# A change to a kernel

A Trainium2 kernel in Tile for eight cores. Each change is traced through the code before it is run; then its result is given, and at the end why.

## The reference

~~~python
import numpy as np
import jax
import jax.numpy as jnp
def _softmax(x, axis=-1):
    return jax.nn.softmax(x, axis=axis)
def _gelu(x):
    return jax.nn.gelu(x, approximate=True)
def _silu(x):
    return jax.nn.silu(x)
def _sigmoid(x):
    return jax.nn.sigmoid(x)
def _layernorm(x, axis=-1, eps=1e-5):
    m = jnp.mean(x, axis=axis, keepdims=True)
    v = jnp.var(x, axis=axis, keepdims=True)
    return (x - m) / jnp.sqrt(v + eps)
def _scatter_add(tgt, idx, src, axis=0):
    return tgt.at[idx].add(src)
def _segment_sum(src, seg, n):
    return jax.ops.segment_sum(src, seg, n)
kernel_name = 'mk_adj_resnorm_d1_adj_512_9267eb'
def setup_float32(seed: int = 0):
    np.random.seed(seed)
    _w = jnp.asarray
    def _rec_inputs():
        import jax
        import jax.numpy as jnp
        _gk = jax.random.key(0)
        x = -0.0002928 + 1 * jax.random.normal(jax.random.fold_in(_gk, 1), (16, 1024, 512), jnp.float32)
        _w = (1.0 + jnp.arange(1024, dtype=jnp.float32)) ** -0.5
        _w = _w / _w.mean()
        _pij = jnp.clip(0.00390625 * _w[:, None] * _w[None, :], 0.0, 1.0)
        _a = jax.random.uniform(jax.random.fold_in(_gk, 2), (1024, 1024)) < _pij
        _af = _a.astype(jnp.float32)
        adj = _af
        return x, adj
    x, adj = _rec_inputs()
    def _L0_gnn_setup():
        import jax, jax.numpy as jnp
        import numpy as np
        B, N, D, H = (4, 2048, 512, 8)
        HD = D // H
        key = jax.random.key(0)
        ks = jax.random.split(key, 10)
        x = jax.random.normal(ks[0], (B, N, D), dtype=jnp.float32)
        adj = (jax.random.uniform(ks[1], (N, N)) < 0.1).astype(jnp.float32)
        s = 1.0 / np.sqrt(D)
        Wq = jax.random.normal(ks[2], (D, D), dtype=jnp.float32) * s
        Wk = jax.random.normal(ks[3], (D, D), dtype=jnp.float32) * s
        Wv = jax.random.normal(ks[4], (D, D), dtype=jnp.float32) * s
        Wo = jax.random.normal(ks[5], (D, D), dtype=jnp.float32) * s
        bq = jnp.zeros((D,), jnp.float32)
        bk = jnp.zeros((D,), jnp.float32)
        bv = jnp.zeros((D,), jnp.float32)
        bo = jnp.zeros((D,), jnp.float32)
        return {'x': x, 'adj': adj, 'Wq': Wq, 'bq': bq, 'Wk': Wk, 'bk': bk, 'Wv': Wv, 'bv': bv, 'Wo': Wo, 'bo': bo}
    _L0_gnn_all = _L0_gnn_setup()
    _L0_gnn_in = {k: v for k, v in _L0_gnn_all.items() if k in ('Wq', 'bq', 'Wk', 'bk', 'Wv', 'bv', 'Wo', 'bo', )}
    del _L0_gnn_all
    return {
        "x": x,
        "adj": adj,
        "L0_gnn_Wq": _L0_gnn_in["Wq"],
        "L0_gnn_bq": _L0_gnn_in["bq"],
        "L0_gnn_Wk": _L0_gnn_in["Wk"],
        "L0_gnn_bk": _L0_gnn_in["bk"],
        "L0_gnn_Wv": _L0_gnn_in["Wv"],
        "L0_gnn_bv": _L0_gnn_in["bv"],
        "L0_gnn_Wo": _L0_gnn_in["Wo"],
        "L0_gnn_bo": _L0_gnn_in["bo"],
    }
def reference_float32(x, adj, L0_gnn_Wq, L0_gnn_bq, L0_gnn_Wk, L0_gnn_bk, L0_gnn_Wv, L0_gnn_bv, L0_gnn_Wo, L0_gnn_bo):
    import jax
    import jax.numpy as jnp
    def _L0_gnn_ref(x, adj, Wq, bq, Wk, bk, Wv, bv, Wo, bo):
        import jax, jax.numpy as jnp
        import numpy as np
        B, N, D, H = (4, 2048, 512, 8)
        HD = D // H
        b, n, d = x.shape
        q = (x @ Wq + bq).reshape(b, n, H, HD)
        k = (x @ Wk + bk).reshape(b, n, H, HD)
        v = (x @ Wv + bv).reshape(b, n, H, HD)
        scores = jnp.einsum('bqhd,bkhd->bhqk', q, k) / jnp.sqrt(jnp.float32(HD))
        scores = scores + (1.0 - adj)[None, None, :, :] * -1000000000.0
        attn = jax.nn.softmax(scores, axis=-1)
        out = jnp.einsum('bhqk,bkhd->bqhd', attn, v).reshape(b, n, d)
        return out @ Wo + bo
    x = _layernorm(x + _L0_gnn_ref(x, adj, L0_gnn_Wq, L0_gnn_bq, L0_gnn_Wk, L0_gnn_bk, L0_gnn_Wv, L0_gnn_bv, L0_gnn_Wo, L0_gnn_bo), axis=-1)
    return x
def setup_inputs():
    return {k: jnp.asarray(v).astype(jnp.bfloat16) for k, v in setup_float32(0).items()}
def reference(**inputs):
    out = reference_float32(**{k: v.astype(jnp.float32) for k, v in inputs.items()})
    return jax.tree.map(lambda v: v.astype(jnp.bfloat16), out)
~~~

## The kernel

This version passes the check below.

~~~python
import concourse.bass as bass
import concourse.tile as tile
from concourse import mybir
from concourse.kernels.custom_comms.operand import get_peer_info
from concourse.libnrt import PhysicalAddress, logical_to_physical_core_id
BF = mybir.dt.bfloat16
F32 = mybir.dt.float32
ALU = mybir.AluOpType
AF = mybir.ActivationFunctionType
ET = mybir.EngineType
N, D, H, HD = 1024, 512, 8, 64
NB = 2
KT = N // 128
BIG = 3.0e38
TINY = 1.0e-30
EPS = 1e-5
def input_shard_spec():
    return {"x": (("core_a", "core_b", "hbm"), None, None)}
def kernel(tc: tile.TileContext, ins: dict, outs: list) -> None:
    nc = tc.nc
    out = outs[0]
    x = ins["x"]
    stage_dram = nc.dram_tensor("stage_dram", [16, 8, 128, D], BF, kind="Internal")
    groups = [list(range(8))]
    pid = nc.sync.partition_id()
    from contextlib import ExitStack
    with ExitStack() as es:
        P = lambda **k: es.enter_context(tc.tile_pool(**k))
        const = P(name="const", bufs=1)
        qk = P(name="qk", bufs=1)
        pp = P(name="pp", bufs=10)
        work = P(name="work", bufs=3)
        sps = P(name="sps", bufs=3, space=bass.MemoryType.PSUM)
        mps = P(name="mps", bufs=2, space=bass.MemoryType.PSUM)
        W = {}
        for n in ("Wk", "Wq", "Wv", "Wo"):
            W[n] = const.tile([128, 4, D], BF, name=n)
        xT = [const.tile([128, 4, N], BF, name=f"xT{b}") for b in range(NB)]
        xb = [const.tile([128, KT, D], BF, name=f"xb{b}") for b in range(NB)]
        mask = const.tile([128, KT, N], BF, name="mask")
        bqk = const.tile([128, 3, 4], BF, name="bqk")
        bo_r = const.tile([1, D], BF, name="bo_r")
        ident = const.tile([128, 128], BF, name="ident")
        ones_r = const.tile([1, 128], BF, name="ones_r")
        def wload(eng, n):
            eng.dma_start(out=W[n][:], in_=ins["L0_gnn_" + n][:, :].rearrange("(c p) n -> p c n", p=128))
        wload(nc.scalar, "Wk")
        wload(nc.scalar, "Wq")
        for hh in range(2):
            nc.sync.dma_start_transpose(out=xT[0][:, :, hh * 512:(hh + 1) * 512], in_=x[0, hh * 512:(hh + 1) * 512, :])
        wload(nc.scalar, "Wv")
        for hh in range(2):
            nc.sync.dma_start_transpose(out=mask[:, :, hh * 512:(hh + 1) * 512], in_=ins["adj"][hh * 512:(hh + 1) * 512, :])
        nc.sync.dma_start_transpose(out=xT[1][:], in_=x[1, :, :])
        with nc.allow_non_contiguous_dma(reason="bias columns"):
            for i, n in enumerate(("bq", "bk", "bv")):
                nc.gpsimd.dma_start(out=bqk[:, i, :], in_=ins["L0_gnn_" + n][:].rearrange("(c p) -> p c", p=128))
        nc.gpsimd.dma_start(out=bo_r[:], in_=ins["L0_gnn_bo"][:].unsqueeze(0))
        wload(nc.gpsimd, "Wo")
        for b in range(NB):
            nc.gpsimd.dma_start(out=xb[b][:], in_=x[b, :, :].rearrange("(t p) d -> p t d", p=128))
        bqk_f = const.tile([128, 3, 4], F32, name="bqk_f")
        nc.vector.tensor_copy(bqk_f[:], bqk[:])
        nc.gpsimd.memset(ones_r[:], 1.0)
        mhalf = const.tile([128, 1], F32, name="mhalf")
        nc.gpsimd.memset(mhalf[:], -0.5)
        nc.gpsimd.memset(ident[:], 0.0)
        nc.gpsimd.affine_select(out=ident[:], in_=ident[:], pattern=[[-1, 128]], compare_op=ALU.not_equal,
                                fill=1.0, base=0, channel_multiplier=1)
        V = [const.tile([128, KT, H, 65], BF, name=f"V{b}") for b in range(NB)]
        for b in range(NB):
            nc.gpsimd.memset(V[b][:, :, :, 64:65], 1.0)
        rz_all = const.tile([128, 16, 2, 4], F32, name="rz_all")
        for hh in range(2):
            nc.vector.tensor_scalar(mask[:, :, hh * 512:(hh + 1) * 512], mask[:, :, hh * 512:(hh + 1) * 512],
                                    BIG, TINY, op0=ALU.mult, op1=ALU.max)
        qT, kT = {}, {}
        def proj_qk(kind, b, p, h):
            store, w, bi = (qT, "Wq", 0) if kind == "q" else (kT, "Wk", 1)
            if (b, p) not in store:
                store[(b, p)] = qk.tile([128, N], BF, name=f"{kind}T{p}", tag=f"{kind}T{p}", bufs=2 if p < 2 else 1)
            t = store[(b, p)]
            ps = mps.tile([128, 512], F32, name="m", tag="m")
            for c in range(4):
                nc.tensor.matmul(ps[:], lhsT=W[w][:, c, p * 128:(p + 1) * 128], rhs=xT[b][:, c, h * 512:(h + 1) * 512],
                                 start=c == 0, stop=c == 3)
            nc.vector.tensor_scalar(t[:, h * 512:(h + 1) * 512], ps[:], bqk_f[:, bi, p:p + 1], None, op0=ALU.add)
        def proj_v(b, kt):
            ps = mps.tile([128, 512], F32, name="m", tag="m")
            for c in range(4):
                nc.tensor.matmul(ps[:], lhsT=xT[b][:, c, kt * 128:(kt + 1) * 128], rhs=W["Wv"][:, c, :],
                                 start=c == 0, stop=c == 3)
            nc.scalar.activation(V[b][:, kt, :, 0:64], ps[:].rearrange("p (h d) -> p h d", h=H), AF.Copy)
        cB = const.tile([128, D], BF, name="cB")
        def bias_row():
            ps = mps.tile([128, 512], F32, name="m", tag="m")
            for c in range(4):
                nc.tensor.matmul(ps[0:1, :], lhsT=bqk[:, 2, c:c + 1], rhs=W["Wo"][:, c, :], start=c == 0, stop=c == 3)
            crow = const.tile([1, D], BF, name="crow")
            nc.vector.tensor_tensor(crow[:], ps[0:1, :], bo_r[:], op=ALU.add)
            ps2 = mps.tile([128, 512], F32, name="m", tag="m")
            nc.tensor.matmul(ps2[:], lhsT=ones_r[:], rhs=crow[:], start=True, stop=True)
            nc.vector.tensor_copy(cB[:], ps2[:])
            for b in range(NB):
                nc.gpsimd.tensor_tensor(xb[b][:], xb[b][:], cB[:].unsqueeze(1).to_broadcast([128, KT, D]), op=ALU.add)
        chunks = [(0, 0), (0, 1), (1, 0), (1, 1)]
        ptiles = {}
        attn = {}
        def scores(s, us):
            b, hh = chunks[s // 4]
            p = s % 4
            q0 = hh * 512
            sp = []
            for u in us:
                ps = sps.tile([128, 2, 512], F32, name="s", tag="s")
                for h in range(2):
                    nc.tensor.matmul(ps[:, h, :], lhsT=kT[(b, p)][h * 64:(h + 1) * 64, u * 128:(u + 1) * 128],
                                     rhs=qT[(b, p)][h * 64:(h + 1) * 64, q0:q0 + 512], start=True, stop=True)
                sp.append(ps)
            for u, ps in zip(us, sp):
                if u % 2 == 0:
                    ptiles[(s, u // 2)] = pp.tile([128, 2, 2, 512], BF, name="pt", tag="pt")
                pt = ptiles[(s, u // 2)]
                nc.scalar.activation(pt[:, u % 2, :, :], ps[:], AF.Exp, scale=0.125)
                if u % 2 == 1:
                    m = mask[:, u - 1:u + 1, q0:q0 + 512].unsqueeze(2).to_broadcast([128, 2, 2, 512])
                    nc.vector.tensor_tensor(pt[:], pt[:], m, op=ALU.min)
        def av(s, half):
            b, hh = chunks[s // 4]
            p = s % 4
            ps = mps.tile([128, 2, 2, 65], F32, name="m", tag="m")
            for j in range(2):
                qt = half * 2 + j
                for h in range(2):
                    for kt in range(KT):
                        nc.tensor.matmul(ps[:, j, h, :], lhsT=ptiles[(s, kt // 2)][:, kt % 2, h, qt * 128:(qt + 1) * 128],
                                         rhs=V[b][:, kt, 2 * p + h, :], start=kt == 0, stop=kt == KT - 1)
            c = s // 4
            for j in range(2):
                qt = half * 2 + j
                if p == 0:
                    attn[(c, qt)] = work.tile([128, D], BF, name=f"at{qt}", tag=f"at{qt}", bufs=2)
            if p == 0 and half == 0:
                pass
            rz = rz_all[:, s, half, :].rearrange("p (j h) -> p j h", j=2)
            nc.vector.reciprocal(rz, ps[:, :, :, 64])
            for j in range(2):
                qt = half * 2 + j
                nc.vector.tensor_tensor(attn[(c, qt)][:, p * 128:(p + 1) * 128].rearrange("p (h d) -> p h d", h=2),
                                        ps[:, j, :, 0:64], rz[:, j, :].unsqueeze(2).to_broadcast([128, 2, 64]), op=ALU.mult)
        def oproj(c, qt, send):
            b, hh = chunks[c]
            at = attn.pop((c, qt))
            tp = mps.tile([128, 4, 128], BF, name="m", tag="m")
            for p in range(4):
                nc.tensor.transpose(tp[:, p, :], at[:, p * 128:(p + 1) * 128], ident[:])
            aT = work.tile([128, 4, 128], BF, name="aT", tag="aT")
            nc.scalar.activation(aT[:], tp[:], AF.Copy)
            ps = mps.tile([128, 512], F32, name="m", tag="m")
            for p in range(4):
                nc.tensor.matmul(ps[:], lhsT=aT[:, p, :], rhs=W["Wo"][:, p, :], start=p == 0, stop=p == 3)
            y = work.tile([128, D], F32, name="y", tag="y")
            nc.vector.tensor_tensor(y[:], ps[:], xb[b][:, hh * 4 + qt, :], op=ALU.add)
            st = work.tile([128, 6], F32, name="st", tag="st")
            nc.vector.bn_stats(st[:], y[:])
            mv = work.tile([128, 2], F32, name="mv", tag="mv")
            nc.vector.bn_aggr(mv[:], st[:])
            rs = work.tile([128, 2], F32, name="rs", tag="rs")
            nc.gpsimd.tensor_scalar_add(mv[:, 1:2], mv[:, 1:2], EPS)
            nc.gpsimd.tensor_tensor(rs[:, 0:1], mv[:, 1:2], mhalf[:], op=ALU.pow)
            nc.vector.scalar_tensor_tensor(rs[:, 1:2], mv[:, 0:1], -1.0, rs[:, 0:1], op0=ALU.mult, op1=ALU.mult)
            o = work.tile([128, D], BF, name="o", tag="o", bufs=4)
            nc.scalar.activation(o[:], y[:], AF.Identity, scale=rs[:, 0:1], bias=rs[:, 1:2])
            send(c * 4 + qt, o)
        with tc.collective(replica_groups=groups, shared_outs=[stage_dram[:, :, :, :]], sems=4) as cc:
            def send(i, o):
                b, t = i // 8, i % 8
                nc.sync.dma_start(out=out[b, t * 128:(t + 1) * 128, :], in_=o[:])
                for arm in tc.SwitchCoreId([ET.Pool], n=256):
                    r = arm.logical % 8
                    phys0 = logical_to_physical_core_id(arm.logical - r, arm.node_id_4)
                    dst = PhysicalAddress.from_phys(phys0, node_id=arm.node_id_4)
                    if r:
                        info = get_peer_info(arm.pa, dst)
                        cc.remote_dma(stage_dram[i, r, :, :], o[:], remote_sem=cc.sems[i // 4], pid=info.peer_pid,
                                      routing_id=info.peer_routing_id, dma_engine_mask=info.peer_dma_mask)
                    else:
                        if i == 0:
                            cc.wait_entry_barrier(synchronizes=[stage_dram[:, :, :, :]])
                        if i % 4 == 3:
                            tot = 0
                            for rr in range(1, 8):
                                src = PhysicalAddress.from_phys(
                                    logical_to_physical_core_id(arm.logical + rr, arm.node_id_4), node_id=arm.node_id_4)
                                tot += bin(get_peer_info(src, arm.pa).peer_dma_mask).count("1")
                            cc.wait_inc(cc.sems[i // 4], 4 * tot, acquire=[stage_dram[i - 3:i + 1, :, :, :]])
                if i % 4 == 3:
                    for ii in range(i - 3, i + 1):
                        t = ii % 8
                        for bb in (b,):
                            dst = out[:, t * 128:(t + 1) * 128, :].rearrange("(r b) p d -> b p r d", b=2)[bb][:, 1:8, :]
                            src = stage_dram[ii, 1:8, :, :].rearrange("r p d -> p r d")
                            nc.sync.dma_start(out=dst, in_=src, cond=pid == 0)
            fill = {s: [] for s in range(17)}
            Q = lambda b, p, h: (lambda: proj_qk("q", b, p, h))
            K = lambda b, p: [lambda: proj_qk("k", b, p, 0), lambda: proj_qk("k", b, p, 1)]
            VV = lambda b, ks: [(lambda kt=kt: proj_v(b, kt)) for kt in ks]
            O = lambda c, qs: [(lambda qt=qt: oproj(c, qt, send)) for qt in qs]
            fill[0] = K(0, 1) + [Q(0, 1, 0)] + VV(0, range(8))
            fill[1] = K(0, 2) + [Q(0, 2, 0)] + K(0, 3)
            fill[2] = [Q(0, 3, 0), bias_row, Q(0, 0, 1), Q(0, 1, 1)] + K(1, 0)
            fill[3] = [Q(0, 2, 1), Q(0, 3, 1)] + K(1, 1)
            fill[4] = O(0, [0, 1]) + [Q(1, 0, 0)]
            fill[5] = O(0, [2, 3]) + VV(1, [0, 1])
            fill[6] = VV(1, [2, 3, 4])
            fill[7] = VV(1, [5, 6, 7]) + [Q(1, 1, 0)]
            fill[8] = K(1, 2) + [Q(1, 2, 0)] + O(1, [0, 1])
            fill[9] = K(1, 3) + [Q(1, 3, 0)] + O(1, [2, 3])
            fill[10] = [Q(1, 0, 1), Q(1, 1, 1)]
            fill[11] = [Q(1, 2, 1), Q(1, 3, 1)]
            fill[12] = O(2, [0, 1])
            fill[13] = O(2, [2, 3])
            for s in range(1, 16):
                fill[s] = [lambda s=s: av(s - 1, 0), lambda s=s: av(s - 1, 1)] + fill[s]
            with tc.manual_schedule(engines={ET.PE}):
                for f in K(0, 0) + [Q(0, 0, 0)]:
                    f()
                for s in range(16):
                    bursts = [[0, 1, 2], [3, 4, 5], [6, 7]]
                    fl = fill[s]
                    for i, us in enumerate(bursts):
                        scores(s, us)
                        lo, hi = len(fl) * i // 3, len(fl) * (i + 1) // 3
                        for f in fl[lo:hi]:
                            f()
                av(15, 0)
                av(15, 1)
                for f in O(3, range(4)):
                    f()
~~~

## The check

Each version is built for the chip and then run in the instruction-level simulator with its race detector on. The run must end, and the outputs must be finite and agree with the reference within bounds. A version can fail by a data race, a semaphore race, a deadlock, NaN or inf, wrong values, a read of memory that it has not written, or a refusal by the build. The simulator fills memory that was never written with NaN and refuses most reads of bytes that still belong to an earlier tile. Tile gives a tile its slot at its first write; tiles of one tag take their slots in the order in which the code first writes them, while other ready work may be reordered; a deadlock over slots is found when the kernel is built.

## Change 1, to the kernel above

~~~diff
--- before.py
+++ after.py
@@ -42,25 +42,29 @@
         bo_r = const.tile([1, D], BF, name="bo_r")
         ident = const.tile([128, 128], BF, name="ident")
         ones_r = const.tile([1, 128], BF, name="ones_r")
-        def wload(eng, n):
-            eng.dma_start(out=W[n][:], in_=ins["L0_gnn_" + n][:, :].rearrange("(c p) n -> p c n", p=128))
+        warm = const.tile([128, 512], BF, name="warm")
+        def wload(eng, n, cols=slice(0, D)):
+            eng.dma_start(out=W[n][:, :, cols], in_=ins["L0_gnn_" + n][:, cols].rearrange("(c p) n -> p c n", p=128))
+        def tload(dst, src, hh):
+            nc.sync.dma_start_transpose(out=dst[:, :, hh * 512:(hh + 1) * 512], in_=src[hh * 512:(hh + 1) * 512, :])
+        nc.gpsimd.memset(warm[:], 0.0)
         wload(nc.scalar, "Wk")
+        tload(xT[0], x[0, :, :], 0)
         wload(nc.scalar, "Wq")
-        for hh in range(2):
-            nc.sync.dma_start_transpose(out=xT[0][:, :, hh * 512:(hh + 1) * 512], in_=x[0, hh * 512:(hh + 1) * 512, :])
-        wload(nc.scalar, "Wv")
-        for hh in range(2):
-            nc.sync.dma_start_transpose(out=mask[:, :, hh * 512:(hh + 1) * 512], in_=ins["adj"][hh * 512:(hh + 1) * 512, :])
-        nc.sync.dma_start_transpose(out=xT[1][:], in_=x[1, :, :])
+        tload(xT[0], x[0, :, :], 1)
         with nc.allow_non_contiguous_dma(reason="bias columns"):
             for i, n in enumerate(("bq", "bk", "bv")):
-                nc.gpsimd.dma_start(out=bqk[:, i, :], in_=ins["L0_gnn_" + n][:].rearrange("(c p) -> p c", p=128))
-        nc.gpsimd.dma_start(out=bo_r[:], in_=ins["L0_gnn_bo"][:].unsqueeze(0))
-        wload(nc.gpsimd, "Wo")
+                nc.scalar.dma_start(out=bqk[:, i, :], in_=ins["L0_gnn_" + n][:].rearrange("(c p) -> p c", p=128))
+        tload(mask, ins["adj"], 0)
+        wload(nc.scalar, "Wv")
+        tload(mask, ins["adj"], 1)
+        tload(xT[1], x[1, :, :], 0)
+        tload(xT[1], x[1, :, :], 1)
+        wload(nc.sync, "Wo")
+        nc.sync.dma_start(out=bo_r[:], in_=ins["L0_gnn_bo"][:].unsqueeze(0))
         for b in range(NB):
-            nc.gpsimd.dma_start(out=xb[b][:], in_=x[b, :, :].rearrange("(t p) d -> p t d", p=128))
+            nc.sync.dma_start(out=xb[b][:], in_=x[b, :, :].rearrange("(t p) d -> p t d", p=128))
         bqk_f = const.tile([128, 3, 4], F32, name="bqk_f")
-        nc.vector.tensor_copy(bqk_f[:], bqk[:])
         nc.gpsimd.memset(ones_r[:], 1.0)
         mhalf = const.tile([128, 1], F32, name="mhalf")
         nc.gpsimd.memset(mhalf[:], -0.5)
@@ -71,7 +75,7 @@
         for b in range(NB):
             nc.gpsimd.memset(V[b][:, :, :, 64:65], 1.0)
         rz_all = const.tile([128, 16, 2, 4], F32, name="rz_all")
-        for hh in range(2):
+        def mask_prep(hh):
             nc.vector.tensor_scalar(mask[:, :, hh * 512:(hh + 1) * 512], mask[:, :, hh * 512:(hh + 1) * 512],
                                     BIG, TINY, op0=ALU.mult, op1=ALU.max)
         qT, kT = {}, {}
@@ -110,24 +114,28 @@
             b, hh = chunks[s // 4]
             p = s % 4
             q0 = hh * 512
-            sp = []
+            res = []
             for u in us:
                 ps = sps.tile([128, 2, 512], F32, name="s", tag="s")
                 for h in range(2):
                     nc.tensor.matmul(ps[:, h, :], lhsT=kT[(b, p)][h * 64:(h + 1) * 64, u * 128:(u + 1) * 128],
                                      rhs=qT[(b, p)][h * 64:(h + 1) * 64, q0:q0 + 512], start=True, stop=True)
-                sp.append(ps)
-            for u, ps in zip(us, sp):
-                if u % 2 == 0:
-                    ptiles[(s, u // 2)] = pp.tile([128, 2, 2, 512], BF, name="pt", tag="pt")
-                pt = ptiles[(s, u // 2)]
-                nc.scalar.activation(pt[:, u % 2, :, :], ps[:], AF.Exp, scale=0.125)
-                if u % 2 == 1:
-                    m = mask[:, u - 1:u + 1, q0:q0 + 512].unsqueeze(2).to_broadcast([128, 2, 2, 512])
-                    nc.vector.tensor_tensor(pt[:], pt[:], m, op=ALU.min)
+                res.append((s, u, ps))
+            return res
+        def expo(item):
+            s, u, ps = item
+            if u % 2 == 0:
+                ptiles[(s, u // 2)] = pp.tile([128, 2, 2, 512], BF, name="pt", tag="pt")
+            nc.scalar.activation(ptiles[(s, u // 2)][:, u % 2, :, :], ps[:], AF.Exp, scale=0.125)
+        def domask(s, up):
+            q0 = chunks[s // 4][1] * 512
+            pt = ptiles[(s, up)]
+            m = mask[:, 2 * up:2 * up + 2, q0:q0 + 512].unsqueeze(2).to_broadcast([128, 2, 2, 512])
+            nc.vector.tensor_tensor(pt[:], pt[:], m, op=ALU.min)
         def av(s, half):
             b, hh = chunks[s // 4]
             p = s % 4
+            c = s // 4
             ps = mps.tile([128, 2, 2, 65], F32, name="m", tag="m")
             for j in range(2):
                 qt = half * 2 + j
@@ -135,27 +143,23 @@
                     for kt in range(KT):
                         nc.tensor.matmul(ps[:, j, h, :], lhsT=ptiles[(s, kt // 2)][:, kt % 2, h, qt * 128:(qt + 1) * 128],
                                          rhs=V[b][:, kt, 2 * p + h, :], start=kt == 0, stop=kt == KT - 1)
-            c = s // 4
-            for j in range(2):
-                qt = half * 2 + j
-                if p == 0:
-                    attn[(c, qt)] = work.tile([128, D], BF, name=f"at{qt}", tag=f"at{qt}", bufs=2)
-            if p == 0 and half == 0:
-                pass
+            if p == 0:
+                attn[(c, half)] = work.tile([128, 2, D], BF, name=f"at{half}", tag=f"at{half}", bufs=2)
             rz = rz_all[:, s, half, :].rearrange("p (j h) -> p j h", j=2)
             nc.vector.reciprocal(rz, ps[:, :, :, 64])
-            for j in range(2):
-                qt = half * 2 + j
-                nc.vector.tensor_tensor(attn[(c, qt)][:, p * 128:(p + 1) * 128].rearrange("p (h d) -> p h d", h=2),
-                                        ps[:, j, :, 0:64], rz[:, j, :].unsqueeze(2).to_broadcast([128, 2, 64]), op=ALU.mult)
-        def oproj(c, qt, send):
-            b, hh = chunks[c]
-            at = attn.pop((c, qt))
+            nc.vector.tensor_tensor(attn[(c, half)][:, :, p * 128:(p + 1) * 128].rearrange("p j (h d) -> p j h d", h=2),
+                                    ps[:, :, :, 0:64], rz.unsqueeze(3).to_broadcast([128, 2, 2, 64]), op=ALU.mult)
+        aTs, ys = {}, {}
+        def trans(c, qt):
+            at = attn[(c, qt // 2)]
             tp = mps.tile([128, 4, 128], BF, name="m", tag="m")
             for p in range(4):
-                nc.tensor.transpose(tp[:, p, :], at[:, p * 128:(p + 1) * 128], ident[:])
-            aT = work.tile([128, 4, 128], BF, name="aT", tag="aT")
+                nc.tensor.transpose(tp[:, p, :], at[:, qt % 2, p * 128:(p + 1) * 128], ident[:])
+            aTs[(c, qt)] = aT = work.tile([128, 4, 128], BF, name="aT", tag="aT", bufs=4)
             nc.scalar.activation(aT[:], tp[:], AF.Copy)
+        def omm(c, qt):
+            b, hh = chunks[c]
+            aT = aTs.pop((c, qt))
             ps = mps.tile([128, 512], F32, name="m", tag="m")
             for p in range(4):
                 nc.tensor.matmul(ps[:], lhsT=aT[:, p, :], rhs=W["Wo"][:, p, :], start=p == 0, stop=p == 3)
@@ -166,11 +170,10 @@
             mv = work.tile([128, 2], F32, name="mv", tag="mv")
             nc.vector.bn_aggr(mv[:], st[:])
             rs = work.tile([128, 2], F32, name="rs", tag="rs")
-            nc.gpsimd.tensor_scalar_add(mv[:, 1:2], mv[:, 1:2], EPS)
-            nc.gpsimd.tensor_tensor(rs[:, 0:1], mv[:, 1:2], mhalf[:], op=ALU.pow)
-            nc.vector.scalar_tensor_tensor(rs[:, 1:2], mv[:, 0:1], -1.0, rs[:, 0:1], op0=ALU.mult, op1=ALU.mult)
+            nc.gpsimd.tensor_scalar_add(rs[:, 1:2], mv[:, 1:2], EPS)
+            nc.gpsimd.tensor_tensor(rs[:, 0:1], rs[:, 1:2], mhalf[:], op=ALU.pow)
             o = work.tile([128, D], BF, name="o", tag="o", bufs=4)
-            nc.scalar.activation(o[:], y[:], AF.Identity, scale=rs[:, 0:1], bias=rs[:, 1:2])
+            nc.gpsimd.tensor_scalar(o[:], y[:], mv[:, 0:1], rs[:, 0:1], op0=ALU.subtract, op1=ALU.mult)
             send(c * 4 + qt, o)
         with tc.collective(replica_groups=groups, shared_outs=[stage_dram[:, :, :, :]], sems=4) as cc:
             def send(i, o):
@@ -197,43 +200,71 @@
                 if i % 4 == 3:
                     for ii in range(i - 3, i + 1):
                         t = ii % 8
-                        for bb in (b,):
-                            dst = out[:, t * 128:(t + 1) * 128, :].rearrange("(r b) p d -> b p r d", b=2)[bb][:, 1:8, :]
-                            src = stage_dram[ii, 1:8, :, :].rearrange("r p d -> p r d")
-                            nc.sync.dma_start(out=dst, in_=src, cond=pid == 0)
-            fill = {s: [] for s in range(17)}
-            Q = lambda b, p, h: (lambda: proj_qk("q", b, p, h))
+                        dst = out[:, t * 128:(t + 1) * 128, :].rearrange("(r b) p d -> b p r d", b=2)[b][:, 1:8, :]
+                        src = stage_dram[ii, 1:8, :, :].rearrange("r p d -> p r d")
+                        nc.sync.dma_start(out=dst, in_=src, cond=pid == 0)
+            Q = lambda b, p, h: [lambda: proj_qk("q", b, p, h)]
             K = lambda b, p: [lambda: proj_qk("k", b, p, 0), lambda: proj_qk("k", b, p, 1)]
             VV = lambda b, ks: [(lambda kt=kt: proj_v(b, kt)) for kt in ks]
-            O = lambda c, qs: [(lambda qt=qt: oproj(c, qt, send)) for qt in qs]
-            fill[0] = K(0, 1) + [Q(0, 1, 0)] + VV(0, range(8))
-            fill[1] = K(0, 2) + [Q(0, 2, 0)] + K(0, 3)
-            fill[2] = [Q(0, 3, 0), bias_row, Q(0, 0, 1), Q(0, 1, 1)] + K(1, 0)
-            fill[3] = [Q(0, 2, 1), Q(0, 3, 1)] + K(1, 1)
-            fill[4] = O(0, [0, 1]) + [Q(1, 0, 0)]
-            fill[5] = O(0, [2, 3]) + VV(1, [0, 1])
-            fill[6] = VV(1, [2, 3, 4])
-            fill[7] = VV(1, [5, 6, 7]) + [Q(1, 1, 0)]
-            fill[8] = K(1, 2) + [Q(1, 2, 0)] + O(1, [0, 1])
-            fill[9] = K(1, 3) + [Q(1, 3, 0)] + O(1, [2, 3])
-            fill[10] = [Q(1, 0, 1), Q(1, 1, 1)]
-            fill[11] = [Q(1, 2, 1), Q(1, 3, 1)]
-            fill[12] = O(2, [0, 1])
-            fill[13] = O(2, [2, 3])
-            for s in range(1, 16):
-                fill[s] = [lambda s=s: av(s - 1, 0), lambda s=s: av(s - 1, 1)] + fill[s]
-            with tc.manual_schedule(engines={ET.PE}):
-                for f in K(0, 0) + [Q(0, 0, 0)]:
+            T = lambda c, qs: [(lambda qt=qt: trans(c, qt)) for qt in qs]
+            O = lambda c, qs: [(lambda qt=qt: omm(c, qt)) for qt in qs]
+            fill = {}
+            fill[0] = K(0, 1) + Q(0, 1, 0) + VV(0, range(8))
+            fill[1] = K(0, 2) + Q(0, 2, 0) + K(0, 3)
+            fill[2] = Q(0, 3, 0) + [bias_row] + Q(0, 0, 1) + Q(0, 1, 1) + K(1, 0)
+            fill[3] = Q(0, 2, 1) + Q(0, 3, 1) + K(1, 1)
+            fill[4] = Q(1, 0, 0) + VV(1, [0]) + T(0, [0, 1]) + O(0, [0])
+            fill[5] = T(0, [2, 3]) + O(0, [1, 2]) + VV(1, [1, 2])
+            fill[6] = O(0, [3]) + VV(1, [3, 4, 5])
+            fill[7] = VV(1, [6, 7]) + Q(1, 1, 0) + K(1, 2)
+            fill[8] = Q(1, 2, 0) + K(1, 3) + T(1, [0, 1]) + O(1, [0])
+            fill[9] = T(1, [2, 3]) + O(1, [1, 2]) + Q(1, 3, 0)
+            fill[10] = O(1, [3]) + Q(1, 0, 1) + Q(1, 1, 1)
+            fill[11] = Q(1, 2, 1) + Q(1, 3, 1)
+            fill[12] = T(2, [0, 1]) + O(2, [0])
+            fill[13] = T(2, [2, 3]) + O(2, [1])
+            fill[14] = O(2, [2])
+            fill[15] = O(2, [3])
+            bursts = [[0, 1, 2], [3, 4, 5], [6, 7]]
+            masks = {(s, i): m for s in range(16) for i, m in ((0, [0]), (1, [1, 2]), (2, [3]))}
+            with tc.manual_schedule(engines={ET.PE, ET.Activation, ET.DVE}):
+                wps = mps.tile([128, 512], F32, name="m", tag="m")
+                for i in range(8):
+                    nc.tensor.matmul(wps[:], lhsT=warm[:, 0:128], rhs=warm[:], start=True, stop=True)
+                nc.vector.tensor_copy(bqk_f[:], bqk[:])
+                for f in K(0, 0) + Q(0, 0, 0):
                     f()
+                mask_prep(0)
+                prev = None
                 for s in range(16):
-                    bursts = [[0, 1, 2], [3, 4, 5], [6, 7]]
-                    fl = fill[s]
+                    fl = list(fill[s])
+                    avs = [lambda s=s: av(s - 1, 0), lambda s=s: av(s - 1, 1)] if s else []
+                    first = {12: 0}.get(s, (len(fl) + len(avs)) // 3) if s else 4
+                    order = [fl[:first]]
+                    rem = avs + fl[first:]
+                    order += [rem[:(len(rem) + 1) // 2], rem[(len(rem) + 1) // 2:]]
                     for i, us in enumerate(bursts):
-                        scores(s, us)
-                        lo, hi = len(fl) * i // 3, len(fl) * (i + 1) // 3
-                        for f in fl[lo:hi]:
-                            f()
+                        items = scores(s, us)
+                        todo = list(order[i])
+                        dv = [(lambda m=m: domask(prev[0], m)) for m in masks[prev]] if prev else []
+                        ex = [(lambda it=it: expo(it)) for it in items]
+                        ex.pop(0)()
+                        k = 0
+                        while ex or dv or todo:
+                            if ex:
+                                ex.pop(0)()
+                            if todo:
+                                todo.pop(0)()
+                            if dv:
+                                dv.pop(0)()
+                        prev = (s, i)
+                        if (s, i) == (0, 1):
+                            mask_prep(1)
+                for m in masks[prev]:
+                    domask(15, m)
                 av(15, 0)
+                trans(3, 0)
+                trans(3, 1)
                 av(15, 1)
-                for f in O(3, range(4)):
+                for f in O(3, [0, 1]) + T(3, [2, 3]) + O(3, [2, 3]):
                     f()
~~~

### Trace

1. The diff, hunk by hunk.
 - Loads: `warm` is a new [128, 512] BF tile. `xT[1]` is transposed in two halves. The biases move to the scalar queue. `Wo`, `bo_r` and `xb` move to the sync queue. The `bqk_f` copy moves later.
 - `mask_prep(hh)` becomes a function called later.
 - `scores` is split into `scores`, `expo` and `domask` (tags `s`, `pt`).
 - `av`: `attn` is now [128, 2, D] per half (tags `at0`, `at1`), with one multiply for both j.
 - `oproj` is split into `trans` and `omm`. `aT` gets bufs=4. The normalisation moves to the Pool engine.
 - `send`: only the one-trip `bb` loop goes.
 - Schedule: new `fill` and `order`; PE, Activation and DVE are all ordered by hand; `wps` is a new `m` tile.

2. Loads. Are two transposing streams now possible? Every `tload` uses `nc.sync.dma_start_transpose`; the scalar queue carries only plain copies. The Trainium skill's DMA page warns about transposes in flight from different streams, and only one stream exists here. Each `tload` takes a [512, 512] (xT) or [512, 1024] (mask) source into `dst[:, :, hh*512:(hh+1)*512]`, that is [128, 4, 512] or [128, 8, 512]. The two `xT[1]` calls cover columns 0:512 and 512:1024, so the tile is fully written. `wload` with the default `cols` is the whole matrix.

3. Warm-up. `nc.gpsimd.memset(warm[:], 0.0)` writes all 512 columns before `lhsT=warm[:, 0:128], rhs=warm[:]` reads them. The output is 512 fp32, one 2 KiB bank. Does a tile that nobody reads hold its slot? Its only accessors are eight matmuls, so it frees after the eighth. K(0,0,0) takes the other `m` slot and K(0,0,1) reuses this one.

4. `bqk_f` is copied before the first `proj_qk`, which reads `bqk_f[:, bi, p:p + 1]`; all three `bqk` columns are loaded before that. `mask_prep(0)` precedes the loop. `mask_prep(1)` follows (0,1). Columns 512: are first used where `chunks[s // 4][1]` is 1, at s=4. Both halves are prepared once, before use.

5. Score slots. `sps` has three two-bank slots. At (0,0) three tiles are written, and their three `expo` calls finish in that trip's `while`. At (0,1) PE waits for those exponentials, which precede it in ACT's order. The last burst uses two. No exponential of a burst sits behind a PE instruction that needs its slot. PSUM is 3·2 + 2 = 8 banks, unchanged.

6. Mask coverage. After burst 0, u=0,1,2 exist and `masks[(s,0)]` is [0] (u 0,1). After burst 1 it is [1, 2] (u 2 to 5). After burst 2 it is [3] (u 6,7). Each runs in the following burst. Does the lambda see the wrong `prev`? `domask(prev[0], m)` is called inside the `while`, and `prev = (s, i)` comes after it, so the old value is used. Tile 3 of s-1 is masked in burst 0 of s; `avs` begins in `order[1]`. At s=12, `first` is 0, so burst 0 has no filler but its `dv` still drains. At the end `domask(15, 3)` precedes `av(15, 0)`.

7. `pt` slots. At s the live tiles are four of s-1 plus up to four of s; `av(s-1, 1)` lies in `order[1]` or `order[2]` of s. Peak 8 of 10, so no ACT write waits on an `av` that comes after it.

8. Filler deadlines.
 - s=0 has 11 items cut 4, 4, 3: K(0,1), Q(0,1,0) and all V[0] complete before s=1.
 - K(0,3) comes at s=1 and Q(0,3,0) at s=2, used at s=3. Q(0,2,1) and Q(0,3,1) come at s=3, used at 6 and 7.
 - `kT2` has one buffer. K(1,2) at s=7 follows the last read of kT(0,2) at s=6. K(1,3) is in s=8, after kT(0,3) at s=7. The matching Q tiles at s=8 and s=9 also follow their old readers.
 - V[1] ends at s=7, and `av(8)` runs at s=9. Q(1,2,1) and Q(1,3,1) at s=11 are used at 14 and 15.

9. Attention tiles. s=4: `first` = 7//3 = 2, so Q and VV go first, then av(3,0), av(3,1), T(0,0), then T(0,1), O(0,0). Transposes follow the last p. s=5 starts T(0,2), T(0,3), already complete from s=4. s=12: av(11) pair, then T. s=13: `first`=1, T(2,2) reads half 1 finished at s=12; T(2,3) follows av(12). With two buffers, c=3 at s=13 takes c=1's slot, whose last transpose was at s=9. In the tail, trans(3,0) and trans(3,1) read half 0 only, written by av(15,0) just before.

10. `av` multiply. Output view [128, 2, 2, 64], PSUM input [128, 2, 2, 64] with steps 130, 65, 1, scalars `rz.unsqueeze(3)` broadcast over 64. Does `rz[j, h]` match? The reciprocal of `ps[:, :, :, 64]` fills (j h) in the same order. Three free dimensions, one PSUM input: the PSUM page's limit of one is kept.

11. `aT`: T0, T1, O0, T2, T3 leaves three live; the four slots are never exceeded. `m` slots: each tile's evacuation is traced right after its matmuls, and before the next `m` tile in the same function (`bias_row`: `crow` before `ps2`). With three engines in traced order every wait points backward.

12. Pool arithmetic. `rs[:, 1:2]` = var + EPS, `rs[:, 0:1]` = that to the power -0.5, then `(y - mean) * rstd`: layernorm. All operands are SBUF (`y`, `mv`, `rs`, `mhalf`, `o`), so GpSimd's bar on PSUM is respected, and both pointer scalars are F32. The GPSIMD page warns that Q7 cores are not a barrier to each other, but every partition reads only its own row, and Tile adds the semaphores.

13. Could core 0's Pool `wait_inc` block work its peers need? Peers r≠0 only send; their progress needs no later `o` from core 0. The order of sends stays i = 0 to 15, so the i == 0 barrier and the i % 4 == 3 wait keep their places. `o` has four slots, freed by earlier DMAs. Counts `4 * tot` and destinations are untouched.

14. Space: `warm` and one `aT` add 2 KiB per partition; the visible sum is near 171 KiB of about 208.

15. Weighing. No certain or possible fault emerged. The riskiest new access is `av` reading a late-masked `pt`; `rem = avs + fl[first:]`, placed after burst 0, closes it. The builder's handling of three hand-ordered engines is the remaining uncertainty. The forecast is that it passes.

Verdict before the run: it passes the check (chance of passing: 86 in 100).

### Result

The version passed the check.

## Why change 1 passed

A near version produced NaN or inf:

~~~text
concourse.bass_interp.WorkerFailure: Worker process crashed during simulation: 1 (exit code 1), 2 (exit code 1), 3 (exit code 1), 4 (exit code 1), 5 (exit code 1), 6 (exit code 1), 7 (exit code 1), 8 (exit code 1)
Worker 1 raised bass_rust.NonfiniteError: m_2340 has 16384 nan elements, 25%
(The other workers' errors are in this exception's `raised`, and on stderr.)
~~~

From that version to this one:

~~~diff
--- before.py
+++ after.py
@@ -218,5 +218,5 @@
             fill[6] = O(0, [3]) + VV(1, [3, 4, 5])
             fill[7] = VV(1, [6, 7]) + Q(1, 1, 0) + K(1, 2)
-            fill[8] = Q(1, 2, 0) + T(1, [0, 1]) + O(1, [0]) + K(1, 3)
+            fill[8] = Q(1, 2, 0) + K(1, 3) + T(1, [0, 1]) + O(1, [0])
             fill[9] = T(1, [2, 3]) + O(1, [1, 2]) + Q(1, 3, 0)
             fill[10] = O(1, [3]) + Q(1, 0, 1) + Q(1, 1, 1)
@@ -240,20 +240,11 @@
                     fl = list(fill[s])
                     avs = [lambda s=s: av(s - 1, 0), lambda s=s: av(s - 1, 1)] if s else []
-                    rest = len(fl) + len(avs)
+                    first = {12: 0}.get(s, (len(fl) + len(avs)) // 3) if s else 4
+                    order = [fl[:first]]
+                    rem = avs + fl[first:]
+                    order += [rem[:(len(rem) + 1) // 2], rem[(len(rem) + 1) // 2:]]
                     for i, us in enumerate(bursts):
                         items = scores(s, us)
-                        n = rest * (i + 1) // 3 - rest * i // 3
-                        if i == 0:
-                            cur = fl[:n]
-                            fl = fl[n:] if n <= len(fl) else []
-                            if s and len(cur) < n:
-                                pass
-                            todo = cur
-                            if i == 0:
-                                fl = avs + fl
-                        else:
-                            todo, fl = fl[:n], fl[n:]
-                            if i == 2:
-                                todo, fl = todo + fl, []
+                        todo = list(order[i])
                         dv = [(lambda m=m: domask(prev[0], m)) for m in masks[prev]] if prev else []
                         ex = [(lambda it=it: expo(it)) for it in items]
~~~

The most breakable place is the order of `trans` after the `av` that fills its last columns. `at[:, qt % 2, p * 128:(p + 1) * 128]` with p=3 is written only by `av(s - 1, half)` one step later, so all of `T(1, [0, 1])` must follow `av(7, 0)` in s=8.

The near version took `n = rest * (i + 1) // 3 - rest * i // 3` items from `fl` before putting `avs` in front. At s=8 that is 8 // 3 = 2 items, `Q(1, 2, 0)` and `trans(1, 0)`, both ahead of `av(7, 0)`. The message fits: 16384 of 65536 elements is one 128 by 128 block of the `m` tile `tp`. The pair is not named, but only s=8 fits: it runs before s=12, no other step puts a transpose ahead of its `av`, and c=1 gets the second `at0` slot, never written before. At s=12, 5 // 3 = 1 put `trans(2, 0)` ahead of `av(11, 0)` too; not run that far, as far as the message shows.

In this version `fill[8]` has `K(1, 3)` before the transposes, so `first` = 2 covers only `Q(1, 2, 0)` and half of `K(1, 3)`. `{12: 0}` empties the first burst of s=12, and `rem = avs + fl[first:]` puts the rest after `avs`. The rule, from the code and the check: traced order decides, and the simulator fills memory that was never written with NaN.

On a chip. No chip run of this version is shown, and a pass in the simulator leaves that open.

The trace in hindsight. The forecast was right. Step 9 decided it: it traces the transposes against `av` at s=4, 5, 12, 13 and the tail, all recounted correct. It leaves out s=8, where the near version failed, and s=9; there `first` is 2 both times, giving a Q and a K half, then `trans(1, 2)` and `trans(1, 3)`, whose half was finished at s=8.

Step 5 is false in "their three `expo` calls finish in that trip's `while`": one runs before it, at `ex.pop(0)()`, and two inside.

Step 15 named the masked `pt` as the riskiest access, a lesser risk than `trans`. The run settles its doubt about three hand-ordered engines for the simulator. Step 13 reaches a true answer, but its question supposes that `cc.wait_inc` holds Pool: by default it executes nothing, and core 0's later accesses to the `stage_dram` rows in `acquire=` wait for the count. No step rested on left-out lines.

To carry over. When filler work is re-split into bursts by counts, compute at every step which items land before the producers moved to a later burst, and check that no consumer of the previous step's last block is among them.
